# A change to a kernel

A Trainium2 kernel in raw Bass. Each change is traced through the code before it is run; then its result is given, and at the end why.

## The inputs

The reference program's inputs, by name, type and shape:

~~~text
x: float32 [64, 128, 128]
adj: float32 [64, 128, 128]
L0_gnn_W: float32 [128, 128]
L0_gnn_b: float32 [128]
L1_gnn_W1: float32 [128, 64]
L1_gnn_b1: float32 [128]
L1_gnn_W2: float32 [128, 128]
L1_gnn_b2: float32 [128]
L1_gnn_Wa: float32 [128, 128]
L1_gnn_Wd1: float32 [128, 128]
L1_gnn_bd1: float32 [128]
L1_gnn_Wd2: float32 [128, 128]
L1_gnn_bd2: float32 [128]
L2_gnn_W1: float32 [128, 128]
L2_gnn_b1: float32 [128]
L2_gnn_W2: float32 [128, 128]
L2_gnn_b2: float32 [128]
L2_gnn_W_ih: float32 [384, 128]
L2_gnn_W_hh: float32 [384, 128]
L2_gnn_b_ih: float32 [384]
L2_gnn_b_hh: float32 [384]
L3_gnn_W: float32 [256, 128]
L3_gnn_b: float32 [128]
~~~

## The kernel

This version passes the check below. Parts that the changes do not touch are left out, as marked.

~~~python
from contextlib import ExitStack
import numpy as np
import concourse.bass as bass
from concourse import mybir
F32 = mybir.dt.float32
BF16 = mybir.dt.bfloat16
I32 = mybir.dt.int32
ALU = mybir.AluOpType
ACT = mybir.ActivationFunctionType
AX = mybir.AxisListType
B, N, D = 64, 128, 128
NG = 64
# ... lines 13 to 21 stand in the diff
STEPS = G * UNROLL
NO_SLOT = 200.0
CUTOFF = 5.0
WIDTH = np.float32(CUTOFF) / np.float32(NG - 1)
COEFF = float(np.float32(-0.5) / (WIDTH * WIDTH))
LN2 = float(np.log(2.0))
SOFT_MAX = 20.0
EXP_MAX = float(np.exp(SOFT_MAX))
LN_EPS = 1e-5
# ... lines 31 to 36 stand in the diff
def active(h, n):
    return not isinstance(h, int) or 0 <= h < n
def group_steps(eng, body, depth, head=6):
# ... lines 40 to 46 left out
def chunk_steps(eng, step, depth):
    for k in range(UNROLL):
        step(0, k, k)
    with eng.Fori(1, G) as m:
        for k in range(UNROLL):
            step(m, k, m * UNROLL + k)
    for k in range(depth):
        step(G, k, STEPS + k)
def graph_steps(eng, body, depth):
    for t in range(4):
        body(t, t % 2)
    with eng.Fori(0, (B - 4) // 2) as i:
        for u in range(2):
# ... lines 60 to 65 stand in the diff
def carries():
    side = [None] * UNROLL
    for k in reversed(range(UNROLL)):
# ... lines 69 to 75 stand in the diff
    ctx = ExitStack()
    with ctx:
        def sb(name, shape, dt=F32):
            return ctx.enter_context(nc.sbuf_tensor(name, shape, dt))
        def sem(name):
            return ctx.enter_context(nc.semaphore(name))
        X = sb("X", [128, B * D])
        AT = sb("AT", [128, B * N])
        YR = sb("YR", [128, 2, B * N])
        Y, R = YR[:, 0, :], YR[:, 1, :]
        RANK = sb("RANK", [128, B * N], BF16)
        IOTA = sb("IOTA", [128, (NS + 4) * N], BF16)
        WT = sb("WT", [128, NW, 128])
        W0 = sb("W0", [128, 128])
        W3 = sb("W3", [128, 2, 128])
        ident = sb("ident", [128, 128])
# ... lines 92 to 97 stand in the diff
        STATB = sb("STATB", [128, 2, GB * 8 + 16])
# ... lines 99 to 105 stand in the diff
        b1c, b2c, bd1c, m1c = (COLB[:, k:k + 1] for k in range(4))
        brz = COLB[:, 4:6]
        bin_, bhn = COLB[:, 6:7], COLB[:, 9:10]
        offc = COLB[:, 10:11]
        bih, bhh = COLB[:, 4:7], COLB[:, 7:10]
        DEG, LNS, LNB = STAT[:, 0, :], STAT[:, 1, :], STAT[:, 2, :]
        def bank(k, n=1):
            return PS[:, k * 512:(k + n) * 512]
        class Carve:
            def __init__(self):
                self.at = 0
# ... lines 117 to 123 stand in the diff
        def by4(ap):
            return ap.rearrange("p (b n) -> p b n", b=GB)
# ... lines 126 to 130 left out
        s_gp = sem("gpsimd_constants")
# ... lines 132 to 140 left out
        s_rank = sem("rank_counted")
        s_rks = sem("rank_stored")
# ... lines 143 to 171 left out
        s_io = sem("iota_moved")
# ... lines 173 to 176 left out
        s_l3 = {n: sem(f"l3_{n}") for n in ("ac0", "ac1", "act", "ac", "oh", "c1", "r1", "c2", "c3",
                                            "z", "acc", "fold", "x")}
        s_l3r = sem("l3_relu")
        s_l3p = sem("l3_remainders")
        s_gl = {n: sem(f"l3g_{n}") for n in ("ac", "act", "acs", "sh", "oh", "c1", "r1", "c2", "c3", "z",
# ... lines 182 to 187 stand in the diff
            eng.sem_inc(s_passed, 1)
        c = Carve()
# ... lines 190 to 193 left out
        ADJ = [c(GC), c(GC)]
        MASK = [c(GC // 2, BF16), c(GC // 2, BF16)]
# ... lines 196 to 198 left out
        HB = [c(GC), c(GC)]
        TB = [c(GC), c(GC)]
        XB = [c(GC), c(GC)]
        UB = [c(GC), c(GC)]
        VB = [c(GC), c(GC)]
        RZ = [c(2 * GC), c(2 * GC)]
# ... lines 205 to 212 left out
        GS = [c(CC), c(CC)]
        HS = c(10 * N).rearrange("p (s i) -> p s i", i=N)
# ... lines 215 to 240 stand in the diff
                    one_round(r)
                    if last_dma:
# ... lines 243 to 248 stand in the diff
            def load_adj(t, u):
                if not active(t, G):
# ... lines 251 to 262 left out
            def save_ac(base):
                def step(m, k, t):
                    h = t - 1
                    if not active(h, STEPS):
                        return
                    sp.wait_ge(s_zc, due(h + 1, base))
                    sp.dma_start(acD[bass.ds(h + base, 1)].rearrange("c h w -> (c h) w"),
                                 ZC[0:NG + 1:NG, :]).then_inc(s_acd, 16)
                return step
            chunk_steps(sp, save_ac(0), 1)
# ... lines 273 to 279 stand in the diff
            sp.wait_ge(s_phase, 30)
            sp.drain().then_inc(s_phase, 1)
# ... lines 282 to 307 left out
        def _(pool):
            nc.gpsimd.memset(ident[:, :], 0.0).then_inc(s_gp, 1)
            nc.gpsimd.memset(identb[:, :], 0.0).then_inc(s_gp, 1)
            nc.gpsimd.memset(upto[:, :], 0.0).then_inc(s_gp, 1)
            nc.gpsimd.memset(ones[:, :], 1.0).then_inc(s_gp, 1)
            nc.gpsimd.memset(MLN2[:, :], -LN2).then_inc(s_gp, 1)
            nc.gpsimd.memset(PINF[:, :], -0.5).then_inc(s_gp, 1)
# ... lines 315 to 321 stand in the diff
                                    base=0, pattern=[[-1, 128]], channel_multiplier=1).then_inc(s_gp, 1)
            nc.gpsimd.affine_select(out=upto[:, :], in_=upto[:, :], compare_op=ALU.is_gt, fill=1.0,
                                    base=0, pattern=[[1, 128]], channel_multiplier=-1).then_inc(s_gp, 1)
            for at, n in ((0, NS), (NS, 4)):
# ... lines 326 to 336 stand in the diff
            pool.wait_ge(s_phase, 5)
            def ln_root(layer, add_bias=None):
# ... lines 339 to 359 left out
            def weigh(base, rbase):
                def step(m, k, t):
                    if not active(t, STEPS):
                        return
                    u = k % 2
                    b, slot, split = place(m, k)
                    if slot == 0 or split:
                        b2, q = (b + 1, 2 * k // BPG + 1) if split else (b, 2 * k // BPG)
                        pool.wait_ge(s_gp2, due((b2 - 1) * BPG, base * 2))
                        pool.sem_inc(s_passed, 1)
                        nc.gpsimd.tensor_copy(RF[q % 2], R[:, gsl(b2, 128)]).then_inc(s_rf, 1)
                    pool.wait_ge(s_oh, due(t + 1, base))
                    pool.wait_ge(s_z, due(t - 1, base))
                    pool.sem_inc(s_passed, 1)
                    nc.gpsimd.tensor_tensor(slots_of(PA[u], split), slots_of(OH[u], split),
                                            spread(AT, b, split), ALU.mult).then_inc(s_pa, 1)
                    pool.wait_ge(s_pa, due(t + 1, base))
                    pool.wait_ge(s_gp2, due(2 * (t - 1), base * 2))
                    nc.gpsimd.tensor_tensor(PA2[u], PA[u], PA[u], ALU.mult).then_inc(s_pa2, 1)
                return step
# ... lines 380 to 386 stand in the diff
                if active(t, G):
                    pool.wait_ge(s_p5[6], due(t - 1))
                    nc.gpsimd.tensor_tensor(by4(XB[u]), by4(X[:, gsl(t)]),
                                            ROWB[:, 1:2, :].to_broadcast([128, GB, 128]), ALU.add)\
# ... lines 391 to 397 left out
            def blend(t, u):
                h = t - 1
                if active(h, G):
# ... lines 401 to 406 left out
                    nc.gpsimd.tensor_tensor(UB[v], UB[v], RZ[v][:, GC:2 * GC], ALU.mult).then_inc(s_p8[7], 1)
                    pool.wait_ge(s_p8[7], due(h + 1))
                    nc.gpsimd.tensor_tensor(UB[v], UB[v], NB_[v], ALU.add).then_inc(s_p8[8], 1)
# ... lines 410 to 415 stand in the diff
            many = pool.value_load(FLAG[0:1, 0:1], min_val=0, max_val=1)
            with pool.If(many > 0):
                pool.nop()
            with pool.Else():
                def remainders(t, u):
                    if active(t, B):
# ... lines 422 to 427 left out
                        nc.gpsimd.tensor_tensor(PARTS[u][:, 2], REM[u], PARTS[u][:, 1], ALU.subtract)\
                          .then_inc(s_l3["c3"], 1)
                graph_steps(pool, remainders, 0)
            pool.drain().then_inc(s_phase, 1)
# ... lines 432 to 438 stand in the diff
                    nc.vector.reduce_sum(DEG[:, bass.ds(t * GB, GB)], by4(ADJ[u]), AX.X).then_inc(s_deg, 1)
                    dve.wait_ge(s_at, due(t + 1))
                    dve.wait_ge(s_rank, due(t - 1))
                    nc.vector.tensor_scalar(MASK[u], AT[:, gsl(t)], 0.0, None, ALU.not_equal).then_inc(s_mask, 1)
# ... lines 443 to 445 left out
                if active(h, G):
                    dve.wait_ge(s_rank, due(h + 1))
                    dve.wait_ge(s_mask, due(h * 2 + 2))
                    nc.vector.tensor_tensor(RANK[:, gsl(h)], RANK[:, gsl(h)], bank(2 + (1 - u)), ALU.add)\
# ... lines 450 to 455 stand in the diff
            nc.vector.tensor_tensor(COLB[:, 4:6], COLB[:, 4:6], COLB[:, 7:9], ALU.add).then_inc(s_prep, 1)
            nc.vector.reduce_sum(SUMW2, NATW[:, W2, :], AX.X).then_inc(s_prep, 1)
            nc.vector.tensor_tensor(W3[:, 0, :], W3N[:, 0, :], W3N[:, 1, :], ALU.subtract).then_inc(s_prep, 1)
            nc.vector.tensor_copy(W3[:, 1, :], W3N[:, 1, :]).then_inc(s_prep, 1)
            dve.wait_ge(s_prep, 5)
# ... lines 461 to 470 stand in the diff
            def ln_stats(layer, t, u):
# ... lines 472 to 522 left out
            def edges1(base, rbase, general):
                def step(m, k, t):
# ... lines 525 to 561 left out
                    if active(h, STEPS):
                        pre = bank(2 if u == 0 else 6, 2)
# ... lines 564 to 572 left out
            many = dve.value_load(FLAG[0:1, 0:1], min_val=0, max_val=1)
            with dve.If(many > 0):
                with dve.Fori(1, NR) as r:
                    nc.vector.tensor_scalar(IOTA[:, :], IOTA[:, :], float(NS), None, ALU.add).then_inc(s_io, 1)
# ... lines 577 to 582 stand in the diff
                if active(t, G):
                    dve.wait_ge(s_p5[0], due(t + 1))
                    dve.wait_ge(s_p5[5], due(t - 1))
                    nc.vector.tensor_scalar(TB[u], bank(u), bd1c, SOFT_MAX, ALU.add, ALU.min).then_inc(s_p5[1], 1)
# ... lines 587 to 646 left out
            with dve.If(many > 0):
# ... lines 648 to 652 left out
                with dve.Fori(0, B) as b:
# ... lines 654 to 667 left out
                    with dve.Fori(0, NR) as r:
# ... lines 669 to 673 left out
                        nc.vector.tensor_scalar(SHR[:, :], RANK[:, gsl(b, N)], SHV[:, 0:1], None, ALU.add)\
                          .then_inc(s_gl["sh"], 1)
# ... lines 676 to 682 stand in the diff
                        dve.wait_ge(s_gl["acc"], due(n * BPG + 1))
                        nc.vector.tensor_scalar(AC[0], bank(6)[:, 0:NS], 0.0, None, ALU.max)\
# ... lines 685 to 687 left out
                        for kb in range(BPG):
                            dve.wait_ge(s_gl["z"], due(n * BPG + kb + 2))
                            dve.wait_ge(s_gl["acc"], due(n * BPG + kb + 1))
                            for q in range(4):
                                s = kb * 4 + q
                                last = nc.vector.scalar_tensor_tensor(
# ... lines 694 to 703 left out
                    nc.vector.tensor_tensor(X[:, gsl(b, D)], X[:, gsl(b, D)], ACC[0][:, 0, :], ALU.add)\
                      .then_inc(s_gl["x"], 1)
# ... lines 706 to 738 stand in the diff
                        nc.vector.tensor_tensor(a[:, 0, :], a[:, 0, :], a[:, 1, :], ALU.max)\
                          .then_inc(s_l3["fold"], 1)
                        dve.wait_ge(s_l3["fold"], due(h * 2 + 2))
                        nc.vector.tensor_tensor(X[:, gsl(h, D)], X[:, gsl(h, D)], a[:, 0, :], ALU.add)\
# ... lines 743 to 747 left out
        def _(act):
# ... lines 749 to 820 left out
            def edges1(base):
                def step(m, k, t):
                    h = t - 1
                    if active(h, STEPS):
                        u = (k - 1) % 2
                        act.wait_ge(s_z, due(h + 1, base))
                        act.wait_ge(s_acd, due(h * 16, base * 16))
                        nc.scalar.copy(ZC, bank(0)).then_inc(s_zc, 1)
                        act.wait_ge(s_pre, due(h - 1, base))
                        nc.scalar.activation(GA[u], bank(0), ACT.Square, bias=offc).then_inc(s_sq, 1)
                        act.wait_ge(s_sq, due(h + 1, base))
                        nc.scalar.activation(GA[u], GA[u], ACT.Exp, scale=COEFF).then_inc(s_g, 1)
                    e = t - 2
                    if active(e, STEPS):
                        v = k % 2
                        act.wait_ge(s_hm, due(e - 1, base))
                        act.wait_ge(s_gp2, due(2 * e + 1, base * 2))
                        nc.scalar.copy(GS[v][:, 0:HC], bank(1)).then_inc(s_gc, 1)
                        act.wait_ge(s_pre, due(e + 1, base))
                        act.wait_ge(s_wf, due(e - 1, base))
                        nc.scalar.activation(SP[v], bank(2 if v == 0 else 6, 2), ACT.Exp, bias=b1c).then_inc(s_ex, 1)
                        act.wait_ge(s_min, due(e + 1, base))
                        nc.scalar.activation(SP[v], SP[v], ACT.Ln, bias=1.0).then_inc(s_ln, 1)
                        act.wait_ge(s_gp2, due(2 * e + 2, base * 2))
                        nc.scalar.copy(GS[v][:, HC:CC], bank(1)).then_inc(s_gc, 1)
                return step
# ... lines 847 to 853 stand in the diff
                if active(t, G):
                    act.wait_ge(s_p5[1], due(t + 1))
                    nc.scalar.activation(TB[u], TB[u], ACT.Exp).then_inc(s_p5[2], 1)
# ... lines 857 to 910 left out
            many = act.value_load(FLAG[0:1, 0:1], min_val=0, max_val=1)
            with act.If(many > 0):
                act.nop()
# ... lines 914 to 932 stand in the diff
                            nc.scalar.copy(PARTS[u][:, 1], REM[u]).then_inc(s_l3["c2"], 1)
                graph_steps(act, edges3, 1)
            act.drain().then_inc(s_phase, 1)
            act.wait_ge(s_phase, 50)
# ... lines 937 to 943 stand in the diff
                    pe.wait_ge(s_at, due(t - 1))
                    for q in range(GB):
                        last = nc.tensor.transpose(bank(u)[:, q * N:(q + 1) * N], ADJ[u][:, q * N:(q + 1) * N],
                                                   ident[:, :])
                    last.then_inc(s_tp, 1)
                h = t - 1
# ... lines 950 to 958 stand in the diff
                    last = nc.tensor.transpose(bank(4 + k // GB)[:, (q - k) * 128:(q - k + 1) * 128],
                                               NATW[:, q, :], ident[:, :])
                last.then_inc(s_wt, 1)
# ... lines 962 to 969 left out
            def layer0(t, u):
                h = t - 2
                if active(h, G):
                    pe.wait_ge(s_h, due(h + 1))
                    pe.wait_ge(s_p2[1], due(h - 1))
                    for q in range(GB):
                        last = mm(bank(u)[:, q * N:(q + 1) * N], HB[u][:, q * D:(q + 1) * D],
# ... lines 977 to 1012 left out
            def edges1(base, rbase):
                def step(m, k, t):
# ... lines 1015 to 1022 left out
                    if active(e, STEPS):
# ... lines 1024 to 1038 left out
                        for q in range(2):
                            last = mm(bank((2 if v == 0 else 6) + q), WT[q * NG:(q + 1) * NG, W1, :],
# ... lines 1041 to 1052 left out
                    if active(f, STEPS):
                        filters(1).then_inc(s_wf, 1)
                return step
# ... lines 1056 to 1062 stand in the diff
                if active(t, G):
                    pe.wait_ge(s_p5[4], due(t - 1))
                    mm(bank(u), WT[:, WD1, :], Y[:, gsl(t)], start=True, stop=True).then_inc(s_p5[0], 1)
                h = t - 2
                if active(h, G):
                    pe.wait_ge(s_p5[4], due(h + 1))
                    pe.wait_ge(s_p5[6], due(h - 1))
                    for q in range(GB):
                        last = mm(bank(2 + u)[:, q * D:(q + 1) * D], TB[u][:, q * N:(q + 1) * N], WT[:, WD2, :],
# ... lines 1072 to 1174 left out
            with pe.Else():
                def edges3(t, u):
                    if active(t, B):
# ... lines 1178 to 1180 left out
                        nc.tensor.transpose(bank(6 + u)[:, 0:NS], ACT_[u][0:NS, :], ident[0:NS, 0:NS])\
                            .then_inc(s_l3["act"], 1)
                    h = t - 1
                    if active(h, B):
# ... lines 1185 to 1195 stand in the diff
            pe.wait_ge(s_phase, 50)
_INS = ['x', 'adj', 'L0_gnn_W', 'L0_gnn_b', 'L1_gnn_W1', 'L1_gnn_b1', 'L1_gnn_W2', 'L1_gnn_b2', 'L1_gnn_Wa',
        'L1_gnn_Wd1', 'L1_gnn_bd1', 'L1_gnn_Wd2', 'L1_gnn_bd2', 'L2_gnn_W1', 'L2_gnn_b1', 'L2_gnn_W2',
        'L2_gnn_b2', 'L2_gnn_W_ih', 'L2_gnn_W_hh', 'L2_gnn_b_ih', 'L2_gnn_b_hh', 'L3_gnn_W', 'L3_gnn_b']
def kernel(**inputs):
# ... lines 1201 to 1203 left out
    arrays, io = {}, {}
    for name in _INS:
        a = np.ascontiguousarray(inputs[name])
        arrays[name + "_dram"] = a
        io[name] = nc.dram_tensor(name + "_dram", a.shape, mybir.dt.from_np(a.dtype), kind="ExternalInput").ap()
    io["out"] = nc.dram_tensor("out_dram", (B, N, D), F32, kind="ExternalOutput").ap()
# ... lines 1210 to 1212 left out
~~~

## The check

Each version is built for the chip and then run in the instruction-level simulator with its race detector on. The run must end, and the outputs must be finite and agree with the reference within bounds. A version can fail by a data race, a semaphore race, a deadlock, NaN or inf, wrong values, a read of memory that it has not written, or a refusal by the build. The simulator fills memory that was never written with NaN and refuses most reads of bytes that still belong to an earlier tile. The race detector takes semaphore waits and drains, with what follows from them, as order. Queue order serves between TensorE's matmuls and transposes, except in the row-tile case below; on another engine it does not order a compute instruction's write after an earlier compute instruction's read, whatever the distance. It also counts as data races, when nothing orders them, two engines on one PSUM bank and 32-partition quadrant, reads included; two matmuls from different row tiles of one tiling mode into one bank and quadrant; and two Pool instructions in which different Q7 cores both read or both write the same 16 partitions, the cores being counted from each operand's start partition. A wait on an engine's compute instruction covers its earlier compute instructions. Most reads of SBUF or PSUM bytes last written under another tensor's name are refused, padding included.

## Change 1, to the kernel above

~~~diff
--- before.py
+++ after.py
@@ -13,9 +13,12 @@
 GB = 4
 G = B // GB
 GC = GB * D
-NS = 16
+NS = 12
+NS3 = 20
+LATE = NS3 - NS
 NR = -(-N // NS)
 BPG = NS // 4
+BPG3 = NS3 // 4
 CC = 2 * GC
 HC = GC
 UNROLL = GB * BPG // 2
@@ -31,6 +34,7 @@
 DEG_EPS = 1e-8
 WA, W1, W2, WD1, WD2, M1, M2, IH, HH = 0, 1, 2, 3, 4, 5, 6, 7, 10
 NW = 13
+WORK_SIZE = 12900
 LOADS = 26
 def due(value, base=0):
     return 0 if isinstance(value, int) and value <= 0 else value + base
@@ -60,6 +64,14 @@
             body(i * 2 + (4 + u), u)
     for t in range(B, B + depth):
         body(t, t % 2)
+def late_steps(eng, body):
+    for t in range(8):
+        body(t, t % 2, t % 4)
+    with eng.Fori(0, (G - 8) // 4) as i:
+        for k in range(4):
+            body(i * 4 + (8 + k), k % 2, k)
+    for t in range(G, G + 6):
+        body(t, t % 2, t % 4)
 def place(m, k):
     j = 2 * k
     return m * GB + j // BPG, 4 * (j % BPG), j % BPG == BPG - 1
@@ -69,7 +81,8 @@
         _, slot, split = place(0, k)
         if slot or split:
             after_ = side[k + 1] if k + 1 < UNROLL else None
-            side[k] = 0 if split else 9 if after_ == 0 else 0
+            after_split = k > 0 and place(0, k - 1)[2]
+            side[k] = 0 if split else 9 if after_ == 0 or after_split else 0
     return side
 CARRY = carries()
 def build(nc, io):
@@ -92,6 +105,16 @@
         identb = sb("identb", [128, 128], BF16)
         upto = sb("upto", [128, 128], BF16)
         ones = sb("ones", [128, NG])
+        onesb = sb("onesb", [128, 128], BF16)
+        OV = sb("OV", [128, B])
+        OVB = sb("OVB", [128, B], BF16)
+        OFFE = sb("OFFE", [128, B])
+        OFFI = sb("OFFI", [128, B])
+        ACL = sb("ACL", [128, B * LATE])
+        IOTAC = sb("IOTAC", [128, N])
+        NEGC = sb("NEGC", [1, GC], BF16)
+        CS = sb("CS", [128, LATE])
+        B2R = sb("B2R", [128, N])
         ROWB = sb("ROWB", [128, 4, 128])
         COLB = sb("COLB", [128, 16])
         STAT = sb("STAT", [128, 3, B])
@@ -99,7 +122,7 @@
         ONE = sb("ONE", [1, 128])
         MX = sb("MX", [128, 24])
         FLAG = sb("FLAG", [1, 8], I32)
-        WORK = sb("WORK", [128, 14000])
+        WORK = sb("WORK", [128, WORK_SIZE])
         PS = ctx.enter_context(nc.psum_tensor("PS", [128, 8 * 512], F32))
         acD = nc.dram_tensor("ac_slots", (NR * STEPS, 2, HC), F32, kind="Internal").ap()
         ac_rows = acD.rearrange("c h w -> (c h w)").rearrange("(g s i) -> g s i", s=NS, i=N)
@@ -117,7 +140,7 @@
             def __call__(self, words, dt=F32):
                 a = WORK[:, self.at:self.at + words]
                 self.at += words
-                assert self.at <= 14000, self.at
+                assert self.at <= WORK_SIZE, self.at
                 return a if dt == F32 else a.bitcast(dt)
         def gsl(t, k=GC):
             return bass.ds(t * k, k)
@@ -182,6 +205,11 @@
                                              "acc", "fold", "x")}
         s_out = sem("out_stored")
         s_flag = sem("flag_made")
+        s_off = sem("late_offsets")
+        s_ladj = [sem("late_adj0"), sem("late_adj1")]
+        s_late = {n: sem(f"late_{n}") for n in (
+            "edge", "ri", "rib", "ofb", "ag", "ags", "ma", "rk", "pa", "pa2", "z", "sm", "sq", "g", "rit", "ritc",
+            "d1", "d", "pre", "gath", "acv", "acl", "ex", "mn", "ln", "sp", "wf", "m1", "m2", "y", "ya", "b2")}
         def leave_round(eng, r):
             eng.drain().then_inc(s_gen, 1)
             eng.wait_ge(s_gen, due(r * 5))
@@ -215,26 +243,43 @@
         YT = c(N)
         RF = [c(128), c(128)]
         c = Carve()
-        OH3 = [c(NS * N // 2, BF16).rearrange("p (s i) -> p s i", i=N) for _ in range(2)]
+        LADJ = [c(GC), c(GC)]
+        RI = [c(GC) for _ in range(4)]
+        RIT = [c(GC) for _ in range(4)]
+        UPTO = c(GC)
+        OFB = [c(GC // 2, BF16) for _ in range(2)]
+        RIB = [c(GC // 2, BF16) for _ in range(2)]
+        AGS = [c(GC), c(GC)]
+        MA = [c(GC // 2, BF16) for _ in range(2)]
+        LPA = [c(GC), c(GC)]
+        LPA2 = [c(GC), c(GC)]
+        LGA = c(GC)
+        LSP = [c(GC), c(GC)]
+        LM = c(GC)
+        LD1 = c(GB * LATE)
+        LD = [c(GB * LATE), c(GB * LATE)]
+        c = Carve()
+        OH3 = [c(NS3 * N // 2, BF16).rearrange("p (s i) -> p s i", i=N) for _ in range(2)]
         PARTS = [c(3 * D, BF16).rearrange("p (k w n) -> p k w n", k=3, w=2) for _ in range(2)]
         REM = [c(2 * D).rearrange("p (w n) -> p w n", w=2) for _ in range(2)]
         ACT_ = [c(N), c(N)]
         AC = [c(NS), c(NS)]
         ACC = [c(GC).rearrange("p (s o) -> p s o", o=D) for _ in range(2)]
-        MSG = [[c(GC).rearrange("p (s o) -> p s o", o=D) for _ in range(BPG - 1)] for _ in range(2)]
+        MSG = [[c(GC).rearrange("p (s o) -> p s o", o=D) for _ in range(BPG3 - 1)] for _ in range(2)]
         SHR = c(N // 2, BF16)
         SHV = c(1)
+        IOTA3 = c(NS3 * N // 2, BF16).rearrange("p (s i) -> p s i", i=N)
         def spread(ap, b, split):
             if split:
                 return ap[:, bass.ds(b * N, 2 * N)].rearrange("p (g a i) -> p g a i", g=2, a=1)\
                     .to_broadcast([128, 2, 4, N])
             return ap[:, gsl(b, N)].rearrange("p (a i) -> p a i", a=1).to_broadcast([128, 8, N])
         def spread_rank(b):
-            return RANK[:, gsl(b, N)].rearrange("p (a i) -> p a i", a=1).to_broadcast([128, NS, N])
+            return RANK[:, gsl(b, N)].rearrange("p (a i) -> p a i", a=1).to_broadcast([128, NS3, N])
         def slots_of(ap, split):
             return ap.rearrange("p (g s i) -> p g s i", g=2, i=N) if split else \
                 ap.rearrange("p (s i) -> p s i", i=N)
-        def general_rounds(eng, one_round, last_dma=False):
+        def general_rounds(eng, one_round, late, last_dma=False):
             many = eng.value_load(FLAG[0:1, 0:1], min_val=0, max_val=1)
             with eng.If(many > 0):
                 with eng.Fori(1, NR) as r:
@@ -243,6 +288,12 @@
                         eng.wait_ge(s_acd, due((r + 1) * (16 * STEPS)))
                         eng.sem_inc(s_passed, 1)
                     leave_round(eng, r)
+            with eng.Else():
+                late_steps(eng, late)
+        def slot_adj(v, b, s):
+            return AC[v][:, s:s + 1] if s < NS else ACL[:, bass.ds(b * LATE + (s - NS), 1)]
+        def g4(ap, q):
+            return ap[:, q * N:(q + 1) * N]
         block = ctx.enter_context(nc.Block())
         @block.sync
         def _(sp):
@@ -273,7 +324,12 @@
             sp.wait_ge(s_acd, 16 * STEPS)
             sp.drain().then_inc(s_phase, 1)
             sp.wait_ge(s_phase, 20)
-            general_rounds(sp, lambda r: chunk_steps(sp, save_ac(r * STEPS), 1), last_dma=True)
+            def late(t, u, r4):
+                if active(t, G):
+                    sp.wait_ge(s_late["ag"], due(t - 1))
+                    sp.dma_start(by4(LADJ[u]), io["adj"][bass.ds(t * GB, GB), :, :]
+                                 .rearrange("b i j -> i b j")).then_inc(s_ladj[u], 16)
+            general_rounds(sp, lambda r: chunk_steps(sp, save_ac(r * STEPS), 1), late, last_dma=True)
             sp.drain().then_inc(s_phase, 1)
             sp.wait_ge(s_phase, 25)
             sp.drain().then_inc(s_phase, 1)
@@ -315,7 +371,8 @@
             nc.gpsimd.memset(MX[:, :], 0.0).then_inc(s_gp, 1)
             nc.gpsimd.memset(COLB[:, 11:16], -0.5).then_inc(s_gp, 1)
             nc.gpsimd.memset(ONE[:, :], 1.0).then_inc(s_gp, 1)
-            pool.wait_ge(s_gp, 9)
+            nc.gpsimd.memset(onesb[:, :], 1.0).then_inc(s_gp, 1)
+            pool.wait_ge(s_gp, 10)
             nc.gpsimd.affine_select(out=ident[:, :], in_=ident[:, :], compare_op=ALU.not_equal, fill=1.0,
                                     base=0, pattern=[[-1, 128]], channel_multiplier=1).then_inc(s_gp, 1)
             nc.gpsimd.affine_select(out=identb[:, :], in_=identb[:, :], compare_op=ALU.not_equal, fill=1.0,
@@ -326,11 +383,18 @@
                 nc.gpsimd.iota(IOTA[:, at * N:(at + n) * N].rearrange("p (s i) -> p s i", i=N),
                                pattern=[[1, n], [0, N]], base=1, channel_multiplier=0,
                                allow_small_or_imprecise_dtypes=True).then_inc(s_gp, 1)
+            nc.gpsimd.iota(IOTAC[:, :], pattern=[[1, N]], base=1, channel_multiplier=0,
+                           allow_small_or_imprecise_dtypes=True).then_inc(s_gp, 1)
+            nc.gpsimd.iota(NEGC[0:1, :].rearrange("p (g c) -> p g c", g=GB), pattern=[[0, GB], [-1, N]],
+                           base=-(NS + 1), channel_multiplier=0, allow_small_or_imprecise_dtypes=True)\
+              .then_inc(s_gp, 1)
+            nc.gpsimd.iota(CS[:, :], pattern=[[-1, LATE]], base=0, channel_multiplier=1,
+                           allow_small_or_imprecise_dtypes=True).then_inc(s_gp, 1)
             for h in range(2):
-                pool.wait_ge(s_gp, 14 + h)
+                pool.wait_ge(s_gp, 18 + h)
                 nc.gpsimd.iota(offc[h * NG:(h + 1) * NG, :], pattern=[[0, 1]], base=0, channel_multiplier=1,
                                allow_small_or_imprecise_dtypes=True).then_inc(s_gp, 1)
-            pool.wait_ge(s_gp, 16)
+            pool.wait_ge(s_gp, 20)
             pool.wait_ge(s_d0, 1)
             nc.gpsimd.tensor_tensor(DEG, DEG, PINF, ALU.pow).then_inc(s_d0, 1)
             pool.drain().then_inc(s_phase, 1)
@@ -380,7 +444,17 @@
             chunk_steps(pool, weigh(0, 0), 0)
             pool.drain().then_inc(s_phase, 1)
             pool.wait_ge(s_phase, 20)
-            general_rounds(pool, lambda r: chunk_steps(pool, weigh(r * STEPS, r * B), 0))
+            def late(t, u, r4):
+                h = t - 3
+                if active(h, G):
+                    v = 1 - u
+                    pool.wait_ge(s_late["pa"], due(h + 1))
+                    pool.wait_ge(s_late["gath"], due(h - 1))
+                    nc.gpsimd.tensor_tensor(LPA2[v], LPA[v], LPA[v], ALU.mult).then_inc(s_late["pa2"], 1)
+                if active(t, G):
+                    pool.wait_ge(s_late["edge"], due(2 * (t + 1)))
+                    nc.gpsimd.tensor_tensor(RI[r4], RI[r4], UPTO, ALU.mult).then_inc(s_late["ri"], 1)
+            general_rounds(pool, lambda r: chunk_steps(pool, weigh(r * STEPS, r * B), 0), late)
             pool.drain().then_inc(s_phase, 1)
             pool.wait_ge(s_phase, 25)
             def xb1(t, u):
@@ -410,6 +484,9 @@
             group_steps(pool, blend, 1)
             pool.drain().then_inc(s_phase, 1)
             pool.wait_ge(s_phase, 40)
+            for at in range(0, NS3, 4):
+                nc.gpsimd.iota(IOTA3[:, at:at + 4, :], pattern=[[1, 4], [0, N]], base=at + 1,
+                               channel_multiplier=0, allow_small_or_imprecise_dtypes=True).then_inc(s_io, 1)
             group_steps(pool, ln_root(3), 0)
             pool.drain().then_inc(s_phase, 1)
             pool.wait_ge(s_phase, 45)
@@ -432,7 +509,7 @@
             pool.wait_ge(s_phase, 50)
         @block.vector
         def _(dve):
-            dve.wait_ge(s_gp, 16)
+            dve.wait_ge(s_gp, 20)
             def ranks(t, u):
                 if active(t, G):
                     dve.wait_ge(s_adj[u], (t - u) * 8 + 16)
@@ -450,6 +527,8 @@
                       .then_inc(s_rks, 1)
                     nc.vector.reduce_max(MX[0:1, bass.ds(h, 1)], PS[0:1, (3 - u) * 512:(4 - u) * 512], AX.X)\
                       .then_inc(s_rks, 1)
+                    nc.vector.tensor_scalar(OV[:, bass.ds(h * GB, GB)], bank(4 + (1 - u))[:, 0:GB], -float(NS), 0.0,
+                                            ALU.add, ALU.max).then_inc(s_rks, 1)
             group_steps(dve, ranks, 1)
             nc.vector.tensor_scalar(offc, offc, -float(WIDTH), None, ALU.mult).then_inc(s_prep, 1)
             dve.wait_ge(s_w, 16 * LOADS)
@@ -461,10 +540,20 @@
             nc.vector.scalar_tensor_tensor(b2c, SUMW2, -LN2, b2c, ALU.mult, ALU.add).then_inc(s_prep, 1)
             dve.wait_ge(s_deg, G)
             nc.vector.tensor_scalar(DEG, DEG, DEG_EPS, None, ALU.add).then_inc(s_d0, 1)
-            dve.wait_ge(s_rks, 2 * G)
-            nc.vector.reduce_max(MX[0:1, G:G + 1], MX[0:1, 0:G], AX.X).then_inc(s_flag, 1)
+            dve.wait_ge(s_rks, 3 * G)
+            nc.vector.tensor_copy(OVB[:, :], OV[:, :]).then_inc(s_off, 1)
+            dve.wait_ge(s_off, 2)
+            nc.vector.tensor_copy(OFFI[:, :], bank(7)[:, 0:B]).then_inc(s_off, 1)
+            nc.vector.tensor_tensor(OFFE[:, :], bank(7)[:, 0:B], OV[:, :], ALU.subtract).then_inc(s_off, 1)
+            dve.wait_ge(s_off, 4)
+            nc.vector.reduce_max(MX[0:1, G + 1:G + 2], OFFI[0:1, :], AX.X).then_inc(s_flag, 1)
             dve.wait_ge(s_flag, 1)
-            nc.vector.tensor_scalar(FLAG[0:1, 0:1], MX[0:1, G:G + 1], float(NS) + 0.5, None, ALU.is_gt)\
+            nc.vector.tensor_scalar(MX[0:1, G:G + 1], MX[0:1, G + 1:G + 2], float(NS3 - N), None, ALU.add)\
+              .then_inc(s_flag, 1)
+            dve.wait_ge(s_flag, 2)
+            nc.vector.reduce_max(MX[0:1, G + 2:G + 3], MX[0:1, 0:G + 1], AX.X).then_inc(s_flag, 1)
+            dve.wait_ge(s_flag, 3)
+            nc.vector.tensor_scalar(FLAG[0:1, 0:1], MX[0:1, G + 2:G + 3], float(NS3) + 0.5, None, ALU.is_gt)\
               .then_inc(s_flag, 1)
             dve.drain().then_inc(s_phase, 1)
             dve.wait_ge(s_phase, 5)
@@ -577,6 +666,70 @@
                     dve.wait_ge(s_io, r)
                     chunk_steps(dve, edges1(r * STEPS, (r * 2) * G, True), 4)
                     leave_round(dve, r)
+            with dve.Else():
+                nc.vector.tensor_scalar(LM[:, 0:N], ident[:, :], b2c, None, ALU.mult).then_inc(s_late["b2"], 1)
+                def late(t, u, r4):
+                    v = 1 - u
+                    h = t - 6
+                    if active(h, G):
+                        dve.wait_ge(s_late["y"], due(h + 1))
+                        nc.vector.tensor_tensor(Y[:, gsl(h)], Y[:, gsl(h)], bank(1), ALU.add)\
+                          .then_inc(s_late["ya"], 1)
+                    h = t - 5
+                    if active(h, G):
+                        dve.wait_ge(s_late["wf"], due(h + 1))
+                        dve.wait_ge(s_late["b2"], 3)
+                        dve.wait_ge(s_late["y"], due(h))
+                        nc.vector.tensor_tensor(by4(LM), by4(bank(7)), B2R[:, :].rearrange("p (a n) -> p a n", a=1)
+                                                .to_broadcast([128, GB, N]), ALU.add).then_inc(s_late["m1"], 1)
+                        dve.wait_ge(s_late["m1"], due(h + 1))
+                        dve.wait_ge(s_late["gath"], due(h + 1))
+                        nc.vector.tensor_tensor(LM, LM, bank(6), ALU.mult).then_inc(s_late["m2"], 1)
+                    h = t - 4
+                    if active(h, G):
+                        dve.wait_ge(s_late["ex"], due(h + 1))
+                        nc.vector.tensor_scalar(LSP[u], LSP[u], EXP_MAX, None, ALU.min).then_inc(s_late["mn"], 1)
+                    h = t - 2
+                    if active(h, G):
+                        dve.wait_ge(s_late["rk"], due(h + 1))
+                        dve.wait_ge(s_late["ags"], due(h + 1))
+                        dve.wait_ge(s_late["z"], due(h - 1))
+                        dve.wait_ge(s_late["sm"], due(h - 1))
+                        dve.wait_ge(s_late["pa2"], due(h - 1))
+                        nc.vector.scalar_tensor_tensor(LPA[u], bank(2), 0.0, AGS[u], ALU.is_equal, ALU.mult)\
+                          .then_inc(s_late["pa"], 1)
+                    h = t - 3
+                    if active(h, G):
+                        offs, adj_c = (bank(5)[:, k:k + GB].rearrange("p (g a) -> p g a", a=1)
+                                       .to_broadcast([128, GB, LATE]) for k in (GB, 0))
+                        d1, d = (a.rearrange("p (g s) -> p g s", g=GB) for a in (LD1, LD[v]))
+                        dve.wait_ge(s_late["sm"], due(h + 1))
+                        dve.wait_ge(s_late["d"], due(h))
+                        nc.vector.tensor_tensor(d1, CS[:, :].rearrange("p (a s) -> p a s", a=1)
+                                                .to_broadcast([128, GB, LATE]), offs, ALU.is_equal)\
+                          .then_inc(s_late["d1"], 1)
+                        dve.wait_ge(s_late["d1"], due(h + 1))
+                        dve.wait_ge(s_late["acv"], due(h - 1))
+                        nc.vector.tensor_tensor(d, d1, adj_c, ALU.mult).then_inc(s_late["d"], 1)
+                    h = t - 1
+                    if active(h, G):
+                        dve.wait_ge(s_late["ags"], due(h + 1))
+                        dve.wait_ge(s_late["rk"], due(h - 1))
+                        nc.vector.tensor_scalar(MA[v], AGS[v], 0.0, None, ALU.not_equal).then_inc(s_late["ma"], 1)
+                    h = t - 4
+                    if active(h, G):
+                        dve.wait_ge(s_late["ln"], due(h + 1))
+                        nc.vector.scalar_tensor_tensor(LSP[u], bank(4), b1c, LSP[u], ALU.add, ALU.max)\
+                          .then_inc(s_late["sp"], 1)
+                    if active(t, G):
+                        c_ = IOTAC[:, :].rearrange("p (a n) -> p a n", a=1).to_broadcast([128, GB, N])
+                        lo, hi = (o[:, bass.ds(t * GB, GB)].rearrange("p (g a) -> p g a", a=1)
+                                  .to_broadcast([128, GB, N]) for o in (OFFE, OFFI))
+                        dve.wait_ge(s_late["rit"], due(t - 3))
+                        nc.vector.tensor_tensor(by4(RI[r4]), c_, lo, ALU.is_gt).then_inc(s_late["edge"], 1)
+                        dve.wait_ge(s_late["ri"], due(t))
+                        nc.vector.tensor_tensor(by4(UPTO), c_, hi, ALU.is_le).then_inc(s_late["edge"], 1)
+                late_steps(dve, late)
             dve.drain().then_inc(s_phase, 1)
             dve.wait_ge(s_phase, 25)
             def nodes1(t, u):
@@ -676,7 +829,7 @@
                         dve.wait_ge(s_gl["sh"], due(b * (2 * NR + 1) + r * 2 + 5))
                         dve.wait_ge(s_gl["z"], due(n * BPG + 1))
                         nc.vector.tensor_tensor(
-                            OH3[0], SHR[:, :].rearrange("p (a i) -> p a i", a=1).to_broadcast([128, NS, N]),
+                            OH3[0][:, 0:NS, :], SHR[:, :].rearrange("p (a i) -> p a i", a=1).to_broadcast([128, NS, N]),
                             IOTA[:, 0:NS * N].rearrange("p (s i) -> p s i", i=N), ALU.is_equal)\
                           .then_inc(s_gl["oh"], 1)
                         dve.wait_ge(s_gl["act"], due(n + 2))
@@ -706,33 +859,32 @@
             with dve.Else():
                 def edges3(t, u):
                     if active(t, B):
-                        dve.wait_ge(s_l3["z"], due((t - 1) * BPG))
-                        nc.vector.tensor_tensor(OH3[u], spread_rank(t), IOTA[:, 0:NS * N]
-                                                .rearrange("p (s i) -> p s i", i=N), ALU.is_equal)\
+                        dve.wait_ge(s_l3["z"], due((t - 1) * BPG3))
+                        nc.vector.tensor_tensor(OH3[u], spread_rank(t), IOTA3, ALU.is_equal)\
                           .then_inc(s_l3["oh"], 1)
                         dve.wait_ge(s_l3["act"], due(t + 1))
-                        dve.wait_ge(s_l3r, due((t - 1) * (BPG - 1)))
+                        dve.wait_ge(s_l3r, due((t - 1) * (BPG3 - 1)))
                         nc.vector.tensor_scalar(AC[u], bank(6 + u)[:, 0:NS], 0.0, None, ALU.max)\
                           .then_inc(s_l3["ac"], 1)
                     h = t - 1
                     if active(h, B):
                         v = 1 - u
                         a, msg = ACC[v], MSG[v]
-                        for kb in range(1, BPG - 1):
-                            dve.wait_ge(s_l3r, due(h * (BPG - 1) + kb + 1))
+                        for kb in range(1, BPG3 - 1):
+                            dve.wait_ge(s_l3r, due(h * (BPG3 - 1) + kb + 1))
                             if kb > 1:
-                                dve.wait_ge(s_l3["acc"], due(h * (BPG - 1) + kb - 1))
+                                dve.wait_ge(s_l3["acc"], due(h * (BPG3 - 1) + kb - 1))
                             nc.vector.tensor_tensor(a, msg[0] if kb == 1 else a, msg[kb], ALU.max)\
                               .then_inc(s_l3["acc"], 1)
-                        dve.wait_ge(s_l3["z"], due(h * BPG + BPG))
-                        dve.wait_ge(s_l3["acc"], due(h * (BPG - 1) + BPG - 2))
+                        dve.wait_ge(s_l3["z"], due(h * BPG3 + BPG3))
+                        dve.wait_ge(s_l3["acc"], due(h * (BPG3 - 1) + BPG3 - 2))
                         for q in range(4):
-                            s = (BPG - 1) * 4 + q
+                            s = (BPG3 - 1) * 4 + q
                             last = nc.vector.scalar_tensor_tensor(
-                                a[:, q, :], bank(BPG - 1)[:, q * D:(q + 1) * D], AC[v][:, s:s + 1], a[:, q, :],
+                                a[:, q, :], bank(BPG3 - 1)[:, q * D:(q + 1) * D], slot_adj(v, h, s), a[:, q, :],
                                 ALU.mult, ALU.max)
                         last.then_inc(s_l3["acc"], 1)
-                        dve.wait_ge(s_l3["acc"], due((h + 1) * (BPG - 1)))
+                        dve.wait_ge(s_l3["acc"], due((h + 1) * (BPG3 - 1)))
                         nc.vector.tensor_tensor(a[:, 0:2, :], a[:, 0:2, :], a[:, 2:4, :], ALU.max)\
                           .then_inc(s_l3["fold"], 1)
                         dve.wait_ge(s_l3["fold"], due(h * 2 + 1))
@@ -847,7 +999,49 @@
             chunk_steps(act, edges1(0), 3)
             act.drain().then_inc(s_phase, 1)
             act.wait_ge(s_phase, 20)
-            general_rounds(act, lambda r: chunk_steps(act, edges1(r * STEPS), 3))
+            def late(t, u, r4):
+                v = 1 - u
+                if isinstance(t, int) and t == 0:
+                    act.wait_ge(s_late["b2"], 2)
+                    nc.scalar.copy(B2R[:, :], bank(7)[:, 0:N]).then_inc(s_late["b2"], 1)
+                h = t - 4
+                if active(h, G):
+                    act.wait_ge(s_late["pre"], due(h + 1))
+                    act.wait_ge(s_late["wf"], due(h - 1))
+                    nc.scalar.activation(LSP[u], bank(4), ACT.Exp, bias=b1c).then_inc(s_late["ex"], 1)
+                h = t - 1
+                if active(h, G):
+                    act.wait_ge(s_late["ag"], due(h + 1))
+                    act.wait_ge(s_late["pa"], due(h - 1))
+                    nc.scalar.copy(AGS[v], bank(0)).then_inc(s_late["ags"], 1)
+                h = t - 4
+                if active(h, G):
+                    act.wait_ge(s_late["mn"], due(h + 1))
+                    nc.scalar.activation(LSP[u], LSP[u], ACT.Ln, bias=1.0).then_inc(s_late["ln"], 1)
+                h = t - 3
+                if active(h, G):
+                    act.wait_ge(s_late["z"], due(h + 1))
+                    act.wait_ge(s_late["pre"], due(h))
+                    nc.scalar.activation(LGA[0:NG, :], bank(3)[0:NG, :], ACT.Square, bias=offc[0:NG, :])\
+                      .then_inc(s_late["sq"], 1)
+                    act.wait_ge(s_late["sq"], due(h + 1))
+                    nc.scalar.activation(LGA[0:NG, :], LGA[0:NG, :], ACT.Exp, scale=COEFF)\
+                      .then_inc(s_late["g"], 1)
+                    act.wait_ge(s_late["rit"], due(h + 1))
+                    act.wait_ge(s_late["y"], due(h - 3))
+                    nc.scalar.copy(RIT[(r4 - 3) % 4], bank(1)).then_inc(s_late["ritc"], 1)
+                if active(t, G):
+                    act.wait_ge(s_late["rk"], due(t - 1))
+                    nc.scalar.copy(by4(OFB[u]), OFFE[:, bass.ds(t * GB, GB)].rearrange("p (g a) -> p g a", a=1)
+                                   .to_broadcast([128, GB, N])).then_inc(s_late["ofb"], 1)
+                    act.wait_ge(s_late["ri"], due(t + 1))
+                    nc.scalar.copy(RIB[u], RI[r4]).then_inc(s_late["rib"], 1)
+                h = t - 4
+                if active(h, G):
+                    act.wait_ge(s_late["acv"], due(h + 1))
+                    nc.scalar.activation(ACL[:, gsl(h, GB * LATE)], bank(5)[:, 16:16 + GB * LATE], ACT.Relu)\
+                      .then_inc(s_late["acl"], 1)
+            general_rounds(act, lambda r: chunk_steps(act, edges1(r * STEPS), 3), late)
             act.drain().then_inc(s_phase, 1)
             act.wait_ge(s_phase, 25)
             def nodes1(t, u):
@@ -914,19 +1108,19 @@
             with act.Else():
                 def edges3(t, u):
                     if active(t, B):
-                        act.wait_ge(s_l3["z"], due((t - 1) * BPG))
+                        act.wait_ge(s_l3["z"], due((t - 1) * BPG3))
                         nc.scalar.copy(PARTS[u][:, 0], YR[:, :, gsl(t, 128)]).then_inc(s_l3["c1"], 1)
                     h = t - 1
-                    for kb in range(BPG - 1):
+                    for kb in range(BPG3 - 1):
                         if active(h, B):
                             v = 1 - u
                             act.wait_ge(s_l3["ac"], due(h + 1))
-                            act.wait_ge(s_l3["z"], due(h * BPG + kb + 1))
-                            act.wait_ge(s_l3["acc"], due((h - 1) * (BPG - 1)))
+                            act.wait_ge(s_l3["z"], due(h * BPG3 + kb + 1))
+                            act.wait_ge(s_l3["acc"], due((h - 1) * (BPG3 - 1)))
                             for q in range(4):
                                 s = kb * 4 + q
                                 last = nc.scalar.activation(MSG[v][kb][:, q, :], bank(kb)[:, q * D:(q + 1) * D],
-                                                            ACT.Relu, scale=AC[v][:, s:s + 1])
+                                                            ACT.Relu, scale=slot_adj(v, h, s))
                             last.then_inc(s_l3r, 1)
                         if kb == 1 and active(t, B):
                             act.wait_ge(s_l3["r1"], due(t + 1))
@@ -937,7 +1131,7 @@
         @block.tensor
         def _(pe):
             mm = nc.tensor.matmul
-            pe.wait_ge(s_gp, 16)
+            pe.wait_ge(s_gp, 20)
             def ranks(t, u):
                 if active(t, G):
                     pe.wait_ge(s_adj[u], (t - u) * 8 + 16)
@@ -950,9 +1144,16 @@
                 if active(h, G):
                     v = 1 - u
                     pe.wait_ge(s_mask, due(h * 2 + 1))
-                    pe.wait_ge(s_rks, due((h - 1) * 2))
-                    mm(bank(2 + v), upto[:, :], MASK[v], start=True, stop=True).then_inc(s_rank, 1)
+                    pe.wait_ge(s_rks, due((h - 1) * 3))
+                    mm(bank(2 + v), upto[:, :], MASK[v], start=True, stop=True)
+                    for q in range(GB):
+                        last = mm(bank(4 + v)[:, q:q + 1], g4(MASK[v], q), onesb[:, 0:1], start=(q == 0), stop=True,
+                                  skip_group_check=True)
+                    last.then_inc(s_rank, 1)
             group_steps(pe, ranks, 1)
+            pe.wait_ge(s_off, 1)
+            mm(bank(7)[:, 0:B], upto[:, :], OVB[:, :], start=True, stop=True).then_inc(s_off, 1)
+            pe.wait_ge(s_off, 4)
             pe.wait_ge(s_w, 16 * LOADS)
             for k in range(0, NW, GB):
                 for q in range(k, min(k + GB, NW)):
@@ -1056,7 +1257,92 @@
             chunk_steps(pe, edges1(0, 0), 3)
             pe.drain().then_inc(s_phase, 1)
             pe.wait_ge(s_phase, 20)
-            general_rounds(pe, lambda r: chunk_steps(pe, edges1(r * STEPS, r * B), 3))
+            def late(t, u, r4):
+                v = 1 - u
+                if isinstance(t, int) and t == 0:
+                    pe.wait_ge(s_late["b2"], 1)
+                    mm(PS[0:NG, 7 * 512:7 * 512 + N], ones[:, :], LM[:, 0:N], start=True, stop=True)
+                    mm(PS[NG:128, 7 * 512:7 * 512 + N], ones[:, :], LM[:, 0:N], start=True, stop=True)\
+                        .then_inc(s_late["b2"], 1)
+                h = t - 4
+                if active(h, G):
+                    pe.wait_ge(s_late["g"], due(h + 1))
+                    pe.wait_ge(s_late["sp"], due(h))
+                    mm(bank(4), WT[0:NG, W1, :], LGA[0:NG, :], start=True, stop=True).then_inc(s_late["pre"], 1)
+                    pe.wait_ge(s_late["pa2"], due(h + 1))
+                    pe.wait_ge(s_late["m2"], due(h))
+                    for q in range(GB):
+                        last = mm(g4(bank(6), q), g4(LPA2[u], q), R[:, bass.ds(h * GC + q * D, D)], start=(q == 0),
+                                  stop=True, skip_group_check=True)
+                    last.then_inc(s_late["gath"], 1)
+                h = t - 5
+                if active(h, G):
+                    pe.wait_ge(s_late["sp"], due(h + 1))
+                    pe.wait_ge(s_late["b2"], 3)
+                    pe.wait_ge(s_late["m1"], due(h))
+                    for q in range(GB):
+                        last = mm(g4(bank(7), q), g4(LSP[v], q), WT[:, W2, :], start=(q == 0), stop=True,
+                                  skip_group_check=True)
+                    last.then_inc(s_late["wf"], 1)
+                h = t - 6
+                if active(h, G):
+                    pe.wait_ge(s_late["m2"], due(h + 1))
+                    pe.wait_ge(s_late["ritc"], due(min(h + 3, G) if isinstance(t, int) else h + 3))
+                    for q in range(GB):
+                        last = mm(g4(bank(1), q), g4(LM, q), g4(RIT[(r4 - 6) % 4], q), start=(q == 0), stop=True,
+                                  skip_group_check=True)
+                    last.then_inc(s_late["y"], 1)
+                h = t - 3
+                if active(h, G):
+                    pe.wait_ge(s_late["pa"], due(h + 1))
+                    pe.wait_ge(s_late["sq"], due(h))
+                    mm(PS[0:NG, 3 * 512:4 * 512], ones[:, :], LPA[v], start=True, stop=True).then_inc(s_late["z"], 1)
+                    pe.wait_ge(s_late["d"], due(h))
+                    pe.wait_ge(s_late["acl"], due(h - 1))
+                    for q in range(GB):
+                        mm(bank(5)[:, q:q + 1], g4(LPA[v], q), ones[:, 0:1], start=(q == 0), stop=True,
+                           skip_group_check=True)
+                    for q in range(GB):
+                        last = mm(bank(5)[:, GB + q:GB + q + 1], g4(RI[(r4 - 3) % 4], q),
+                                  OFFE[:, bass.ds(h * GB + q, 1)], start=False, stop=True, skip_group_check=True)
+                    last.then_inc(s_late["sm"], 1)
+                h = t - 2
+                if active(h, G):
+                    pe.wait_ge(s_late["ma"], due(h + 1))
+                    pe.wait_ge(s_late["ofb"], due(h + 1))
+                    pe.wait_ge(s_late["rib"], due(h + 1))
+                    pe.wait_ge(s_late["pa"], due(h))
+                    mm(bank(2), upto[:, :], MA[u], start=True, stop=True, skip_group_check=True)
+                    mm(bank(2), onesb[0:1, :], NEGC[0:1, :], start=False, stop=True, skip_group_check=True)
+                    for q in range(GB):
+                        last = mm(g4(bank(2), q), g4(OFB[u], q), g4(RIB[u], q), start=False, stop=True,
+                                  skip_group_check=True)
+                    last.then_inc(s_late["rk"], 1)
+                h = t - 1
+                if active(h, G):
+                    pe.wait_ge(s_ladj[v], (h - v) * 8 + 16)
+                    pe.wait_ge(s_late["ri"], due(h + 1))
+                    pe.wait_ge(s_late["ags"], due(h))
+                    for q in range(GB):
+                        last = mm(g4(bank(0), q), g4(LADJ[v], q), g4(RI[(r4 - 1) % 4], q), start=(q == 0), stop=True,
+                                  skip_group_check=True)
+                    last.then_inc(s_late["ag"], 1)
+                h = t - 3
+                if active(h, G):
+                    pe.wait_ge(s_late["ya"], due(h - 2))
+                    pe.wait_ge(s_late["ritc"], due(h))
+                    for q in range(GB):
+                        last = nc.tensor.transpose(g4(bank(1), q), g4(RI[(r4 - 3) % 4], q), ident[:, :])
+                    last.then_inc(s_late["rit"], 1)
+                h = t - 4
+                if active(h, G):
+                    pe.wait_ge(s_late["d"], due(min(h + 2, G) if isinstance(t, int) else h + 2))
+                    pe.wait_ge(s_late["ritc"], due(h + 1))
+                    for q in range(GB):
+                        last = mm(bank(5)[:, 16 + q * LATE:16 + (q + 1) * LATE], g4(RIT[r4], q),
+                                  LD[u][:, q * LATE:(q + 1) * LATE], start=(q == 0), stop=True, skip_group_check=True)
+                    last.then_inc(s_late["acv"], 1)
+            general_rounds(pe, lambda r: chunk_steps(pe, edges1(r * STEPS, r * B), 3), late)
             pe.drain().then_inc(s_phase, 1)
             pe.wait_ge(s_phase, 25)
             def nodes1(t, u):
@@ -1185,11 +1471,11 @@
                         v = 1 - u
                         pe.wait_ge(s_l3["oh"], due(h + 1))
                         pe.wait_ge(s_l3["c3"], due(h + 1))
-                        for kb in range(BPG):
-                            if kb < BPG - 1:
-                                pe.wait_ge(s_l3r, due((h - 1) * (BPG - 1) + kb + 1))
+                        for kb in range(BPG3):
+                            if kb < BPG3 - 1:
+                                pe.wait_ge(s_l3r, due((h - 1) * (BPG3 - 1) + kb + 1))
                             else:
-                                pe.wait_ge(s_l3["acc"], due(h * (BPG - 1)))
+                                pe.wait_ge(s_l3["acc"], due(h * (BPG3 - 1)))
                             slots(PARTS[v], OH3[v], bank(kb), kb).then_inc(s_l3["z"], 1)
                 graph_steps(pe, edges3, 1)
             pe.drain().then_inc(s_phase, 1)
~~~

### Trace

1. Hunks in order.
   - Constants: NS 16 to 12, NS3=20, LATE=8, BPG=3, BPG3=5, WORK_SIZE=12900.
   - `late_steps` walks t=0..7, then a loop of 4, then t=16..21.
   - `carries` condition changes.
   - New SBUF: onesb, OV, OVB, OFFE, OFFI, ACL, IOTAC, NEGC, CS, B2R.
   - New semaphores: s_off, s_ladj, s_late.
   - A late arena in WORK; OH3, MSG and IOTA3 resized or added.
   - `general_rounds` gains an Else that runs `late`.
   - Pool: one memset, three iotas, s_gp totals of 20, the IOTA3 iotas.
   - DVE and PE ranks: degree counts in banks 4/5, offsets in bank 7, a new FLAG.
   - `late` bodies on SP, Pool, DVE, ACT and PE, banks 0 to 7.
   - `edges3` moved to BPG3 and `slot_adj`.

2. Counts of s_gp. The memsets give 10 with onesb, the affine_selects 3 (13), the two IOTA iotas 15, and IOTAC, NEGC and CS 18. `pool.wait_ge(s_gp, 18 + h)` and the two offc iotas reach 20. DVE and PE wait for 20. Closed.

3. Space. New tensors: 256+256+128+256+256+2048+512+1024+32+512 = 5280 bytes. WORK falls by 4400 and IOTA by 1024, so the sum shrinks by 144 bytes. The late arena in words is 1024+2048+2048+512+512+512+1024+512+1024+1024+512+1024+512+32+64 = 12384, below 12900. The L3 arena is 2560+768+512+256+24+1024+4096+64+1+1280 = 10585. The other arenas are partly left out.

4. Ranks. MASK[v] feeds `upto` into bank 2+v and four one-column products into bank 4+v, with start only at q=0. The PSUM page of the Trainium skill says a first matmul clears the bits of the whole bank and quadrants, so columns 1..3 overwrite. DVE makes three s_rks increments per group, and PE waits `due((h - 1) * 3)`. Bank 4+v is thus free before its next use two groups later. Closed.

5. Offsets. s_off goes DVE 1 (OVB), PE 2 (bank 7), DVE 3 and 4. Could the weight transposes into banks 4 to 7 meet DVE reads? `pe.wait_ge(s_off, 4)` precedes them, and DVE reached `s_rks, 3 * G` before its first s_off. DVE's own waits between the ranks loop and that one are on s_w, s_prep and s_deg, none of which needs the weight transposes, so no cycle. MX columns 16, 17 and 18 fit in 24. Closed.

6. L3. s_l3["acc"] gets three increments for kb=1..3 and one for the last, 4 = BPG3-1 per graph; s_l3r gets 4, z gets 5. PE waits at kb=4 for acc `h*4`, the earlier graph's last. Banks 0..4 stay apart from 6 and 7. Slots 12..19 read ACL, written in the earlier phase. Closed by these counts. Whether the IOTA3 iotas overlap words used by layer 3's preparation depends on carve lines left out.

7. Late, start. DVE writes LM[:,0:N] (b2=1), PE writes both halves of bank 7 (b2=2), ACT copies to B2R (b2=3). The two products are column tiles on partitions 0-63 and 64-127. DVE and PE wait for 3 before touching bank 7 again. Closed.

8. Late, per-trip order on each queue at trip t:
   - PE: pre and gath (t-4), wf (t-5), y (t-6), z and sm (t-3), rk (t-2), ag (t-1), rit (t-3), acv (t-4).
   - DVE: ya (t-6), m1 and m2 (t-5), mn (t-4), pa (t-2), d (t-3), ma (t-1), sp (t-4), edge (t).
   - ACT: ex (t-4), ags (t-1), ln (t-4), sq, g and ritc (t-3), ofb and rib (t), acl (t-4).
   - Pool: pa2 (t-3), ri (t).

9. Trips 0..4. At t=1 PE's ag(0) needs ri>=1, which Pool gives at t=0 after edge=2. At t=2 rk(0) needs ma, ofb and rib, done in trips 1, 0 and 0. At t=3 z(0) needs pa(0) from trip 2; ACT's g(0) follows z; rit(0) and ritc(0) follow. At t=4, h=0: pre needs g>=1, sp>=0; gath needs pa2>=1 (Pool trip 3) and m2>=0. DVE's mn(0) gets ex(0), pa(2) gets rk(2), d(1) gets sm(1), ma(3) gets ags(3), and sp(0) gets ln(0). acv(0) needs d>=2 and ritc>=1, both met. All engines get through trip 4.

10. Bank 5 has two readers: DVE's d and ACT's acl. acv(t-4) waits `due(... h + 2)` on d, so d(t-3) is finished before acl(t-4). sm at the next trip waits `due(h - 1)` on acl, which covers acl(t-4). No overlap. Bank 4's readers, ex then sp, are chained through mn and ln. Closed.

11. Bank 6 holds a single gather, so `gath` must wait for `m2` of the earlier group. Can that wait be met where it stands? At t=5 the PE block has h=1:
   `pe.wait_ge(s_late["pa2"], due(h + 1))` needs 2, given by Pool at trip 4 from pa(1). Then `pe.wait_ge(s_late["m2"], due(h))` needs m2>=1, that is m2(0).
   m2 is incremented only by DVE under `h = t - 5`, so m2(0) is in DVE's trip 5. It comes after m1(0), whose first wait is `dve.wait_ge(s_late["wf"], due(h + 1))`, which needs wf>=1.

12. Where is wf(0) issued? Only on PE under `h = t - 5`, with `last.then_inc(s_late["wf"], 1)`. At trip 5 that block stands after the gath block. No wf exists in trips 0..4, since h would be negative and `active` refuses it.

13. The cycle is therefore: PE at gath(1) waits for m2(0); DVE at m1(0) waits for wf(0); wf(0) lies behind gath(1) on the PE queue. PE can pull weight loads ahead, but the Trainium skill states that matmuls start and complete in program order, and the sequencer's wait precedes wf. Neither ACT, Pool nor SP increments wf or m2. No schedule breaks it.

14. Does the path run? The Else branch runs when FLAG is 0: no row above 20 neighbours and no graph with more than 128 late entries. The inputs are not printed, but the late path exists for that case. With FLAG 1 the general rounds run and this cycle is not met.

15. Weighing. The counts in ranks, offsets and L3 close. The overlap of IOTA3 is unseen and belongs to a later phase. The gath/m2/wf cycle at trip 5 is certain on any schedule of the late path and comes first. The forecast is a deadlock, with PE and DVE stopped at t=5.

Verdict before the run: it deadlocks (chance of passing: 4 in 100).

### Result

The version deadlocked.

~~~text
DeadlockException: Deadlock detected!
simulate(): machine quiescent with 22 timeline(s) still parked — deadlock:
  Core 0: PE waits for DVE, DVE waits for PE.
  The program has branches, so an instruction said to be still to come may never run.
  Core 0: PE is stuck at I-8693 (Matmult, kernel.py:1275): late_m2 (Sem248) is 0 and must be >= 1. DVE I-3180 (TensorTensor, kernel.py:687) would add 1, but comes 3 instructions after I-3176, where DVE is stuck; 11 more instructions would add to it.
  Core 0: DVE is stuck at I-3176 (EventSemaphore, just before kernel.py:683): late_wf (Sem246) is 0 and must be >= 1. PE I-8703 (Matmult, kernel.py:1284) would add 1, but comes 8 instructions after I-8693, where PE is stuck; 11 more instructions would add to it.
  Core 0: ACT is stuck at I-6130 (EventSemaphore, just before kernel.py:1016): late_ag (Sem224) is 4 and must be >= 5. PE I-8733 (Matmult, kernel.py:1327) would add 1, but comes 32 instructions after I-8693, where PE is stuck; 7 more instructions would add to it.
  Core 0: PL is stuck at I-1201 (TensorT
~~~

## Trying a fix

Steps 11 to 13 found this fault: PE waits for late_m2 (0, needs 1), DVE for late_wf (0, needs 1). `m1` also waits for `y` of the earlier group, so `gath` must follow both `wf` and `y`; moving `wf` alone would deadlock at trip 6.

~~~diff
--- before.py
+++ after.py
@@ -1270,10 +1270,4 @@
                     pe.wait_ge(s_late["sp"], due(h))
                     mm(bank(4), WT[0:NG, W1, :], LGA[0:NG, :], start=True, stop=True).then_inc(s_late["pre"], 1)
-                    pe.wait_ge(s_late["pa2"], due(h + 1))
-                    pe.wait_ge(s_late["m2"], due(h))
-                    for q in range(GB):
-                        last = mm(g4(bank(6), q), g4(LPA2[u], q), R[:, bass.ds(h * GC + q * D, D)], start=(q == 0),
-                                  stop=True, skip_group_check=True)
-                    last.then_inc(s_late["gath"], 1)
                 h = t - 5
                 if active(h, G):
@@ -1293,4 +1287,12 @@
                                   skip_group_check=True)
                     last.then_inc(s_late["y"], 1)
+                h = t - 4
+                if active(h, G):
+                    pe.wait_ge(s_late["pa2"], due(h + 1))
+                    pe.wait_ge(s_late["m2"], due(h))
+                    for q in range(GB):
+                        last = mm(g4(bank(6), q), g4(LPA2[u], q), R[:, bass.ds(h * GC + q * D, D)], start=(q == 0),
+                                  stop=True, skip_group_check=True)
+                    last.then_inc(s_late["gath"], 1)
                 h = t - 3
                 if active(h, G):
~~~

At trip t, `wf(t-5)` needs `sp(t-5)` and `m1(t-6)`, and `y(t-6)` needs `m2(t-6)` and `ritc(t-4)`, all from trip t-1. DVE can then finish `m2(t-5)` and free bank 6 for `gath(t-4)`. No count, buffer or space total changes. The other late waits close in the same way. The remaining risk is a fault in code not yet run: late values, a race, or the IOTA3 overlap in left-out lines. Chance of passing: 77 in 100.

The patched version failed with a data race.

~~~text
PsumBankConflict: PSUM bank conflict (core 0): PE WRITE(PS) and the earlier Activation READ(PS) both use PSUM bank 5, partitions 0-31, and nothing orders them: the earlier instruction is Activation instruction #1041 and engine PE is only synchronized with Activation instructions through #1040. Two engines may not access one 2048-byte PSUM bank within the same 32-partition quadrant at the same time, reads included and whether or not their bytes overlap (here partitions 0-127 on Activation and 0-127 on PE): the bank is one single-ported RAM per partition and the hardware does not arbitrate. On trn2 the NEFF runs to completion and NRT reports TRAINIUM_NC_ERROR_TYPE_PSUM_COLLISION (NRT_EXEC_COMPLETED_WITH_ERR, code 1004), a colliding read can return corrupted data and a colliding Activation or DVE write is mostly dropped; measured for every pairing of a PE write, an Activation read or write and a DVE read or write in one block, clean across quadrants and across banks. Order the two with a semaphore wait, or put them on different banks. (neuron-cc's scheduler fences such pairs, in a pass 
~~~

### A second try, on top of the first

The first fault is gone: the late path now runs to a fault the deadlock hid. In the message, which is cut at its end, PE writes bank 5 while Activation #1041 reads it; PE is ordered only through #1040. In steady trips, `sm(t-3)` waits for `acl(t-5)` before `acv(t-4)` writes bank 5. At trip 19 the `sm` block has h=16 and is inactive. `acv(15)` waits only for d=16 and ritc=16. ACT's trip 18 ends with `ritc(15)`, then `acl(14)`, which fits #1040 and #1041. So the change gave `acv` no wait of its own on the reader. It has to wait for acl=h. This place serves every trip, tail included. The other late banks carry such a wait; for bank 1, m2 covers the earlier `ya`.

~~~diff
--- before.py
+++ after.py
@@ -1340,4 +1340,5 @@
                 if active(h, G):
                     pe.wait_ge(s_late["d"], due(min(h + 2, G) if isinstance(t, int) else h + 2))
+                    pe.wait_ge(s_late["acl"], due(h))
                     pe.wait_ge(s_late["ritc"], due(h + 1))
                     for q in range(GB):
~~~

`acv(h)` now follows `acl(h-1)`, which ACT issues one trip earlier after `acv(h-1)`, so no cycle arises; in steady trips it repeats the count `sm` already waits for. At trip 19 it asks for 15, which `acl(14)` supplies. No semaphore or space is added. The other late banks' tail trips were recounted and close. What remains is the later phases: values, and whether IOTA3 overlaps words in left-out lines. Chance of passing: 80 in 100.

The patched version passed the check.

The pass confirms that the late pipeline ends and that `acl` before `acv` orders bank 5; no chip ran the patched version. The patch cures both faults. It gives up issuing `gath` ahead of `wf` and `y`, an order that could not be kept; the new wait adds order only at trip 19, as `sm` already gives it in earlier trips. The general rounds did not run here, so they stay unproven.

## Why change 1 failed

The deciding rule of the first fault comes from the code: a wait holds back the later instructions of its queue, and here only those lead to the count it wants. The Trainium skill's page on hangs names unsatisfiable semaphore waits as a cause, so a chip taking this branch would hang too (not run).

The second rule is in the check and on the Trainium skill's PSUM page: two engines may not be on one bank and 32-partition quadrant at once, reads included, even at disjoint columns. A wait in one stage orders the later stages of the same queue too, but only up to the count it asked for; where the stage is inactive, no new count is waited for. A chip gives no order of its own here.

Before the change neither fault could arise: with FLAG at 0 the branch had no late pipeline, and bank 5 had no `acv` and `acl`.

The trace in hindsight. Steps 11 to 13 decided the first run, with the right trip, groups and semaphores; the message settles step 14's doubt, since the late branch ran.

Step 10 is false in "sm at the next trip waits `due(h - 1)` on acl, which covers acl(t-4)": for t=18 there is no such sm, because at t=19 its h is 16 and `active` refuses it. sm(15) at t=18 waits for acl 14, which covers acl(13), so nothing ordered acv(15) at t=19 after ACT's read for acl(14). "No overlap" fails there, and the run of the first try bore it out. The patched version adds `pe.wait_ge(s_late["acl"], due(h))`.

Step 6 left the IOTA3 overlap to left-out lines; the pass shows no failure from it.

To carry over. In a software pipeline on in-order queues, follow each buffer-free wait to its producer and check that nothing the producer needs, directly or through other queues, stands behind that wait in its own queue. Then check in the drain trips that each buffer is still protected, since an inactive stage no longer makes the wait on which a later stage relied.
